# A change to a kernel

A Trainium2 kernel in raw Bass. Each change is traced through the code before it is run; then its result is given, and at the end why.

## The inputs

From the reference program:

~~~python
kernel_name = 'mk_perceiver_d1_seqx_r8_e1b402'
~~~

The reference program's inputs, by name, type and shape:

~~~text
x: float32 [4, 128, 128]
ctx_1024: float32 [4, 2048, 128]
fside_BxSxS2_0: float32 [4, 128, 2048]
mask_Bx1x1xS2_ff0: float32 [4, 1, 1, 2048]
L0_xattn_Wq: float32 [4, 128, 16, 64]
L0_xattn_Wk: float32 [4, 128, 16, 64]
L0_xattn_Wv: float32 [4, 128, 16, 64]
L0_xattn_Wo: float32 [4, 16, 64, 128]
L0_xattn_Wth: float32 [4, 1, 32]
L0_xattn_bth: float32 [4, 32]
L0_xattn_Wto: float32 [4, 32, 1]
L0_xattn_bto: float32 [4, 1]
L0_xattn_Wf1: float32 [4, 128, 512]
L0_xattn_bf1: float32 [4, 512]
L0_xattn_Wf2: float32 [4, 512, 128]
L0_xattn_bf2: float32 [4, 128]
L0_attn_Wq: float32 [16, 128, 8]
L0_attn_bq: float32 [16, 8]
L0_attn_Wk: float32 [16, 128, 8]
L0_attn_bk: float32 [16, 8]
L0_attn_Wv: float32 [16, 128, 8]
L0_attn_bv: float32 [16, 8]
L0_attn_Wo: float32 [128, 128]
L0_attn_bo: float32 [128]
L0_ffn_gate_w: float32 [8, 128]
L0_ffn_w1: float32 [8, 128, 512]
L0_ffn_b1: float32 [8, 512]
L0_ffn_w2: float32 [8, 512, 128]
L0_ffn_b2: float32 [8, 128]
~~~

## The kernel

This version passes the check below. Parts that the changes do not touch are left out, as marked.

~~~python
from contextlib import ExitStack
import concourse.bass as bass
from concourse import mybir
F32 = mybir.dt.float32
F16 = mybir.dt.float16
ALU = mybir.AluOpType
ACT = mybir.ActivationFunctionType
AX = mybir.AxisListType
B, F, D = 4, 128, 128
T = 2048
L, NH, HD = 4, 16, 64
K = 32
FILT = 512
NB = T // 128
FC = FILT // 128
STEPS = L * B
NORM_EPS = 1e-6
Q_UP = 64.0
LN_EPS = 1e-5
NE = 8
SH, SK = 16, 8
NEG = -1.0e9
LOW = -3.0e38
FIRST, MID, LAST = 0, 1, 2
SMALL = {
# ... lines 26 to 31 left out
QUERY_SLOTS = (4, 8, 12, 0)
LAST_SLOTS = 23
def snap(eng, value):
    return value if isinstance(value, int) else eng.snap(value)
def small_count(kind, s, slot, who="av"):
    def n(k, upto=99):
        return sum(1 for j, w in SMALL[k].items() if w in who and j <= upto)
    if kind == FIRST:
        return n(FIRST, slot)
    if kind == MID:
        return (s - 1) * n(MID) + (n(FIRST) + n(MID, slot))
    return n(FIRST) + (STEPS - 2) * n(MID) + n(LAST, slot)
def by_engine(kind, s, slot):
    own = [j for j in SMALL[kind] if j < slot]
    if own:
        j = max(own)
        return SMALL[kind][j], small_count(kind, s, j, SMALL[kind][j])
    if kind == FIRST:
        return None, 0
    w = SMALL[MID][15]
    return w, small_count(kind, s, -1, w)
CHUNKS_A, CHUNKS_V = 3 * NH + NH // 2, NH // 2
def chunks_a(s, slot, c):
    assert c < 3 or slot % 2 == 1
    return s * CHUNKS_A + (3 * (slot - 1) + slot // 2 + c + 1)
def chunks_v(s, slot):
    assert slot % 2 == 0
    return s * CHUNKS_V + slot // 2
def perceiver(nc, a, out):
    xq, xk, xv, xo = (a["L0_xattn_" + n] for n in ("Wq", "Wk", "Wv", "Wo"))
    score_dram = nc.dram_tensor("score_weights", (L, 128, NH, 128), F32, kind="Internal").ap()
    value_dram = nc.dram_tensor("value_weights", (L, 128, NH, 128), F32, kind="Internal").ap()
# ... lines 64 to 67 left out
    with ExitStack() as top:
        def sem(name):
            return top.enter_context(nc.semaphore(name))
        def sbuf(ctx, name, shape, dtype=F32):
            return ctx.enter_context(nc.sbuf_tensor(name, shape, dtype))
        def psum(ctx, name, shape):
            return ctx.enter_context(nc.psum_tensor(name, shape, F32))
# ... lines 75 to 86 left out
def cross_attention(nc, a, top, mem, sem, sbuf, psum, g_):
# ... lines 88 to 95 left out
    w_score = sbuf(mem, "w_score", [128, NH, 128])
    w_value = sbuf(mem, "w_value", [128, NH, 128])
    bias = sbuf(mem, "bias", [128, T])
    bias_sum = sbuf(mem, "bias_sum", [128, T])
    unit = sbuf(mem, "unit", [128, 2, T])
    mask = sbuf(mem, "mask", [128, T])
    gw_all = sbuf(mem, "gw_all", [128, L * 4 * K])
    gw_act = sbuf(mem, "gw_act", [128, 2 * K])
    gw_dve = sbuf(mem, "gw_dve", [128, K])
    gw_pool = sbuf(mem, "gw_pool", [128, 1])
    bf1_t = sbuf(mem, "bf1_t", [128, L * FC])
# ... lines 107 to 109 left out
    x_now = sbuf(mem, "x_now", [128, 128])
    unit_ready, bias_added = sem("unit_ready"), sem("bias_added")
    mask_loaded, mask_summed, mask_ready = sem("mask_loaded"), sem("mask_summed"), sem("mask_ready")
    prologue(nc, a, mem, sem, sbuf, psum, {**g_, **locals()})
    probs = sbuf(mem, "probs", [128, 2, T])
# ... lines 115 to 160 left out
    def at(s, per, off):
        return s * per + off
    def steps(eng, body):
        body(FIRST, 0)
        with eng.Fori(1, STEPS - 1) as s:
            body(MID, s)
        body(LAST, STEPS - 1)
    def slots(kind):
        return range(LAST_SLOTS if kind == LAST else NH)
    block = mem.enter_context(nc.Block())
    @block.sync
    def _(sp):
        def body(kind, s):
            if kind != FIRST:
                sp.wait_ge(small, small_count(kind, s, -1))
                lay = snap(sp, (s - 1) // B)
                sp.dma_start(wf1[:, :], a["L0_xattn_Wf1"][bass.ds(lay, 1), :, :].rearrange("l d n -> d (l n)")).then_inc(ffn_in, 16)
                sp.dma_start(wf2[:, :, :], a["L0_xattn_Wf2"][bass.ds(lay, 1), :, :].rearrange("l (c p) d -> p (l c) d", p=128)).then_inc(ffn_in, 16)
                sp.dma_start(bf2[:, :], a["L0_xattn_bf2"][bass.ds(lay, 1), :]).then_inc(ffn_in, 16)
            if kind == MID:
                sp.wait_ge(small, small_count(kind, s, 0))
                lay = snap(sp, (s + 1) // B)
                sp.dma_start(w_score[:, :, :], score_dram[bass.ds(lay, 1)].rearrange("l p n d -> p (l n) d")).then_inc(w_score_in, 16)
            if kind != LAST:
                sp.wait_ge(bias_added, at(s, K, K + 1))
                b2 = snap(sp, (s + 2) % B)
                sp.dma_start(mask[:, :], mask_dram[bass.ds(b2, 1), :].to_broadcast([128, T])).then_inc(mask_loaded, 16)
            if kind != FIRST:
                b0 = snap(sp, s % B)
                sp.wait_ge(mixing, at(s, NH, -1))
                sp.dma_start(ctx_n[:, 0:NB // 2, :], ctx_dram[bass.ds(b0, 1), :, 0:NB // 2, :].rearrange("b p k d -> p (b k) d")).then_inc(ctx_lo_in, 16)
                sp.wait_ge(mixing, at(s, NH, 0))
                sp.dma_start(ctx_n[:, NB // 2:NB, :], ctx_dram[bass.ds(b0, 1), :, NB // 2:NB, :].rearrange("b p k d -> p (b k) d")).then_inc(ctx_hi_in, 16)
                sp.wait_ge(small, small_count(kind, s, 3))
                lay = snap(sp, s // B)
                sp.dma_start(w_value[:, :, :], value_dram[bass.ds(lay, 1)].rearrange("l p n d -> p (l n) d")).then_inc(w_value_in, 16)
        steps(sp, body)
    @block.gpsimd
    def _(pool):
        def body(kind, s):
            if kind != LAST:
                n = 1 if kind == FIRST else at(s, 2, 0)
                pool.wait_ge(mom_ready, n)
                pool.tensor_tensor(sd[:, 0:1], mom[:, 0, 1:2], half[:, 0:1], ALU.pow).then_inc(sd_ready, 1)
                lay = snap(pool, ((s + 2) % STEPS) // B)
                pool.tensor_copy(gw_pool[:, :], gw_all[:, bass.ds(lay * (4 * K) + 3 * K, 1)]).then_inc(bto_here, 1)
                pool.wait_ge(bto_here, at(s, 1, 1))
                pool.wait_ge(mask_loaded, at(s, 16, 48))
                pool.tensor_tensor(mask[:, :], mask[:, :], gw_pool[:, 0:1].to_broadcast([128, T]), ALU.add).then_inc(mask_summed, 1)
                pool.wait_ge(mask_summed, at(s, 1, 3))
                pool.tensor_tensor(mask[:, :], mask[:, :], half[:, 2:3].to_broadcast([128, T]), ALU.mult).then_inc(mask_ready, 1)
            if kind != FIRST:
                n = at(s, 2, 1) if kind == MID else 2 * s
                pool.wait_ge(mom_ready, n)
                pool.tensor_tensor(sd[:, 1:2], mom[:, 1, 1:2], half[:, 0:1], ALU.pow).then_inc(sd_ready, 1)
                lay = snap(pool, (s - 1) // B)
                pool.tensor_copy(bf1_now[:, :], bf1_t[:, bass.ds(lay * FC, FC)]).then_inc(bf1_ready, 1)
            if kind == LAST:
                pool.wait_ge(mom_ready, 2 * s + 1)
                pool.tensor_tensor(sd[:, 1:2], mom[:, 1, 1:2], half[:, 0:1], ALU.pow).then_inc(sd_ready, 1)
        steps(pool, body)
    @block.tensor
    def _(pe):
        def take_small(kind, s, slot):
            who, n = by_engine(kind, s, slot)
            if who is not None:
                pe.wait_ge(small_out_a if who == "a" else small_out_v, n)
        def scores(kind, s, j):
# ... lines 229 to 282 left out
        def project(kind, s, j):
            head = j - 5
            pe.wait_ge(mix_out, at(s, NH // 2, head // 2 + 1))
            if kind != FIRST and j == 5:
                pe.wait_ge(w_value_in, at(s, 16, 0))
            for i in range(2):
                mm = pe.matmul(ps_m[:, i * 128:(i + 1) * 128], mix_t[:, i * 128:(i + 1) * 128],
                               w_value[:, (head + i) % NH, :], start=True, stop=True)
            mm.then_inc(small, 1)
        def queries(kind, s, j, group):
            if kind == MID and j == 4:
                pe.wait_ge(w_score_in, at(s, 16, 0))
            if j == 4:
                pe.wait_ge(small_out_v, small_count(kind, s, 2, "v"))
            for i in range(4):
                mm = pe.matmul(ps_m[:, i * 128:(i + 1) * 128], w_score[:, 4 * group + i, :], x_t[:, :],
                               start=True, stop=True)
            mm.then_inc(small, 1)
# ... lines 301 to 328 left out
        def body(kind, s):
            for j in slots(kind):
                if j < NH:
                    scores(kind, s, j)
                for i in range(4):
                    if (kind != FIRST or j >= 1) and j <= NH:
                        turn(kind, s, j, i)
                    if (kind != FIRST or j >= 3) and j <= NH + 2:
                        mix(kind, s, j, i)
                    if i == 1:
                        small_product(kind, s, j)
        steps(pe, body)
    @block.scalar
    def _(act):
        def unit_of(kind, s, nxt, k):
            n = at(s, K, nxt * K + k)
            bcol = snap(act, ((s + nxt) % B) * T)
            act.activation(unit[:, k % 2, :], side[:, bass.ds(bcol, T)], ACT.Relu,
                           scale=gw_act[:, k:k + 1], bias=gw_act[:, K + k:K + k + 1]).then_inc(unit_ready, 1)
        def chunk_out(kind, s, j, c, extra=()):
            for x_sem, v in extra:
                act.wait_ge(x_sem, v)
            act.wait_ge(turned, at(s, 4 * NH, 4 * (j - 1) + c + 1))
            dst = probs_t[:, ((j + 1) // 2 + 1) % 2, :].rearrange("p (k h f) -> p k h f", k=NB, h=2)
            act.activation(dst[:, 4 * c:4 * c + 4, (j + 1) % 2, :],
                           ps_t[:, c % 2, :].rearrange("p (k f) -> p k f", k=4), ACT.Copy).then_inc(turned_out_a, 1)
        def body(kind, s):
            for j in slots(kind):
                turning = (kind != FIRST or j >= 1) and j <= NH
                more = kind != LAST
                free = [(bias_added, at(s, K, K + 2 * j))] if more else []
                if turning:
                    chunk_out(kind, s, j, 0, free)
# ... lines 362 to 369 left out
                if j < NH:
                    act.wait_ge(max_ready, at(s, NH, j + 1))
                    act.activation(probs[:, j % 2, :], probs[:, j % 2, :], ACT.Exp, bias=negmax[:, j % 2:j % 2 + 1],
                                   accum_out=sums[:, j:j + 1]).then_inc(exp_ready, 1)
                if more and j == NH - 1:
                    lay = snap(act, ((s + 2) % STEPS) // B)
                    act.activation(gw_act[:, :], gw_all[:, bass.ds(lay * (4 * K), 2 * K)], ACT.Copy).then_inc(gw_act_ready, 1)
                if j in SMALL[kind] and (SMALL[kind][j] == "a" or j in QUERY_SLOTS):
                    act.wait_ge(small, small_count(kind, s, j))
                    if j in (10, 21):
                        act.wait_ge(bf1_ready, s)
                        for c in range(FC):
                            ins = act.activation(hid_t[:, c * 128:(c + 1) * 128], ps_m[:, c * 128:(c + 1) * 128],
                                                 ACT.Relu, bias=bf1_now[:, c:c + 1])
                        ins.then_inc(small_out_a, 1)
                    else:
                        group = QUERY_SLOTS.index(j)
                        act.activation(q_t[:, 0, 4 * group:4 * group + 4, :],
                                       ps_m[:, :].rearrange("p (n f) -> p n f", n=4), ACT.Copy).then_inc(upper_ready, 1)
                free = [(bias_added, at(s, K, K + 2 * j + 1))] if more else []
                if more and j == NH - 1:
                    free.append((gw_act_ready, at(s, 1, 1)))
# ... lines 392 to 397 left out
                if turning and j % 2 == 1:
                    chunk_out(kind, s, j, 3)
                if j % 2 == 0 and (kind != FIRST or j >= 4) and j <= NH + 2:
                    act.wait_ge(mixing, at(s, NH, j - 2))
                    act.activation(mix_t[:, :], ps_u[:, 0:256], ACT.Copy).then_inc(mix_out, 1)
        steps(act, body)
    @block.vector
    def _(dve):
        TOTALS = 5 + 2 * 6, 5 + 2 * 8 + 4
        def body(kind, s):
            done = [0]
            total_first, total_mid = TOTALS
            def count():
                if kind == FIRST:
                    return done[0]
                if kind == MID:
                    return (s - 1) * total_mid + (total_first + done[0])
                return total_first + (STEPS - 2) * total_mid + done[0]
            def chain(ins):
                ins.then_inc(dve_step, 1)
                done[0] += 1
                return ins
            def settle():
                dve.wait_ge(dve_step, count())
            def normalise(w, src, dst, ready):
                chain(dve.tensor_scalar(rs[:, w:w + 1], sd[:, w:w + 1], NORM_EPS, None, ALU.add))
                settle()
                chain(dve.reciprocal(rs[:, w:w + 1], rs[:, w:w + 1]))
                settle()
                dve.tensor_scalar(dst[:, :], src[:, :], mom[:, w, 0:1], rs[:, w:w + 1],
                                  ALU.subtract, ALU.mult).then_inc(ready, 1)
            def add_unit(k):
                dve.wait_ge(unit_ready, at(s, K, K + k + 1))
                dve.wait_ge(bias_added, at(s, K, K + k))
                if k == 0:
                    dve.wait_ge(mask_ready, at(s, 1, 2))
                dve.scalar_tensor_tensor(out=(bias if k == K - 1 else bias_sum)[:, :], in0=unit[:, k % 2, :],
                                         scalar=gw_dve[:, k:k + 1], in1=(mask if k == 0 else bias_sum)[:, :],
                                         op0=ALU.mult, op1=ALU.add).then_inc(bias_added, 1)
            def moments_of(w, rows, column):
                chain(dve.bn_stats(st[:, w, :], rows[:, :]))
                settle()
                dve.memset(pace[:, column:column + 1], 0.0)
                dve.bn_aggr(mom[:, w, :], st[:, w, :]).then_inc(mom_ready, 1)
            def add_head(j, i):
# ... lines 443 to 446 left out
                if i == 1:
                    dve.scalar_tensor_tensor(out=y_sum[:, :], in0=src, scalar=rsum[:, 1:2],
                                             in1=y_sum[:, :], op0=ALU.mult, op1=ALU.add).then_inc(small_out_v, 1)
                elif head == 0:
                    chain(dve.tensor_scalar(y_sum[:, :], src, rsum[:, 0:1], None, ALU.mult))
                else:
                    chain(dve.scalar_tensor_tensor(out=y_sum[:, :], in0=src, scalar=rsum[:, 0:1],
                                                   in1=y_sum[:, :], op0=ALU.mult, op1=ALU.add))
            for j in slots(kind):
                with_small = SMALL[kind].get(j) == "v"
                adds_heads = with_small and j % 2 == 1 and j < 20
                if adds_heads:
                    head = (j - 5) % NH
                    dve.wait_ge(exp_ready, at(s, NH, j - 3))
                    if j != 5 or kind != FIRST:
                        dve.wait_ge(small_out_v, small_count(kind, s, j - 1, "v"))
                    chain(dve.reciprocal(rsum[:, :], sums[:, head:head + 2]))
                if j < NH:
                    for h in range(2):
# ... lines 466 to 470 left out
                        if h == 0 and j == 0 and kind != FIRST:
                            dve.wait_ge(bias_added, at(s, K, K))
                        dve.memset(pace[:, h:h + 1], 0.0)
                        lo, hi = h * (T // 2), (h + 1) * (T // 2)
                        dve.tensor_tensor_reduce(probs[:, j % 2, lo:hi], ps_s[:, lo:hi], bias[:, lo:hi], 1.0 / Q_UP, LOW,
                                                 ALU.add, ALU.max, tops[:, h:h + 1]).then_inc(taken, 1)
                    dve.wait_ge(taken, at(s, 2 * NH, 2 * j + 2))
                    dve.tensor_scalar(negmax[:, j % 2:j % 2 + 1], tops[:, 0:1], tops[:, 1:2], -1.0,
                                      ALU.max, ALU.mult).then_inc(max_ready, 1)
                if kind != LAST and j == 0:
                    lay = snap(dve, ((s + 1) % STEPS) // B)
                    chain(dve.tensor_scalar(gw_dve[:, :], gw_all[:, bass.ds(lay * (4 * K) + 2 * K, K)], 1.0, None,
                                            ALU.mult))
                    bn = snap(dve, ((s + 1) % B) * D)
                    chain(dve.tensor_scalar(x_now[:, :], x_all[:, :, :].rearrange("p b d -> p (b d)")[:, bass.ds(bn, D)],
                                            1.0, None, ALU.mult))
                    settle()
                if kind != LAST:
# ... lines 489 to 499 left out
                elif with_small and j not in QUERY_SLOTS:
# ... lines 501 to 503 left out
                    else:
                        bp = snap(dve, ((s + (3 if j == 14 else 0)) % B) * D)
                        dve.tensor_tensor(x_all[:, :, :].rearrange("p b d -> p (b d)")[:, bass.ds(bp, D)],
                                          ps_m[:, 0:128], x_mid[:, :], ALU.add).then_inc(small_out_v, 1)
                if kind != LAST:
                    add_unit(2 * j + 1)
                if adds_heads:
                    add_head(j, 1)
                if j in (3, 19) and adds_heads:
                    dve.wait_ge(small_out_v, small_count(kind, s, j, "v"))
                    bp = snap(dve, ((s + (3 if j == 3 else 0)) % B) * D)
                    chain(dve.tensor_tensor(x_mid[:, :], x_all[:, :, :].rearrange("p b d -> p (b d)")[:, bass.ds(bp, D)],
                                            y_sum[:, :], ALU.add))
                    settle()
                    moments_of(1, x_mid, 3)
                    if j == 19:
                        dve.wait_ge(sd_ready, 2 * s + 1)
                        normalise(1, x_mid, f_n, fn_ready)
                if j % 2 == 0 and (kind != FIRST or j >= 1) and j <= NH:
                    dve.wait_ge(turned, at(s, 4 * NH, 4 * j))
                    dst = probs_t[:, ((j + 1) // 2 + 1) % 2, :].rearrange("p (k h f) -> p k h f", k=NB, h=2)
                    dve.tensor_copy(dst[:, 12:16, (j + 1) % 2, :],
                                    ps_t[:, 1, :].rearrange("p (k f) -> p k f", k=4)).then_inc(turned_out_v, 1)
                if with_small and j in QUERY_SLOTS:
                    group = QUERY_SLOTS.index(j)
                    heads = slice(4 * group, 4 * group + 4)
                    dve.wait_ge(upper_ready, at(s, 4, 1 + sorted(QUERY_SLOTS).index(j)))
                    dve.tensor_tensor(q_t[:, 1, heads, :], ps_m[:, :].rearrange("p (n f) -> p n f", n=4),
                                      q_t[:, 0, heads, :], ALU.subtract).then_inc(small_out_v, 1)
            return done[0]
        assert body(FIRST, 0) == TOTALS[0]
        with dve.Fori(1, STEPS - 1) as s:
            assert body(MID, s) == TOTALS[1]
        body(LAST, STEPS - 1)
def prologue(nc, a, mem, sem, sbuf, psum, v):
    x_all, ident, ones, half = v["x_all"], v["ident"], v["ones"], v["half"]
    stats, moments, dev, rdev = v["stats"], v["moments"], v["dev"], v["rdev"]
    ctx_t, side, ctx_n, q_t, w_score, w_value = (v[n] for n in ("ctx_t", "side", "ctx_n", "q_t", "w_score", "w_value"))
    bias, bias_sum, unit, mask, gw_all, gw_act, gw_dve, gw_pool = (
        v[n] for n in ("bias", "bias_sum", "unit", "mask", "gw_all", "gw_act", "gw_dve", "gw_pool"))
    x_t, x_n, x_now, bf1_t = v["x_t"], v["x_n"], v["x_now"], v["bf1_t"]
    unit_ready, bias_added, mask_loaded, mask_ready = (v[n] for n in ("unit_ready", "bias_added", "mask_loaded", "mask_ready"))
    mask_summed = v["mask_summed"]
    score_dram, value_dram = v["score_dram"], v["value_dram"]
    weights = [a["L0_xattn_W" + n].rearrange("l d n h -> l d (n h)") for n in "qkv"]
    wo_dram = a["L0_xattn_Wo"].rearrange("l n h d -> l (n h) d").rearrange("l (c p) d -> l p c d", p=128)
    with ExitStack() as tmp:
        raw = sbuf(tmp, "raw", [128, 2, 4 * NH * HD])
        w_t = sbuf(tmp, "w_t", [128, 3, NH // 2, 128])
        bf1_rows = sbuf(tmp, "bf1_rows", [L * FC, 128])
        ps = psum(tmp, "ps_pro", [128, 8, 512])
        filled = sem("filled")
        emptied_a, emptied_v = sem("emptied_a"), sem("emptied_v")
        x_in, gw_in, bf1_in = sem("x_in"), sem("gw_in"), sem("bf1_in")
        side_in = [sem(f"side_in{b}") for b in range(B)]
        raw_in = [sem(f"raw_in{i}") for i in range(2)]
        ctx_in = sem("ctx_in")
        merged_out = sem("score_weights_out"), sem("value_weights_out")
        consts, rows, powed, gw_own = sem("consts"), sem("rows"), sem("powed"), sem("gw_own")
        pro_gw_act = sem("pro_gw_act")
        uppers = sem("uppers")
        fills = []
        for i in range(L):
            fills += [("turn_w", i, w, c) for w in range(3) for c in range(2)]
            fills += [("turn_c", i, 0, c) for c in range(4)]
            fills += [("merge", i, w, c) for w in range(2) for c in range(4)]
        fills += [("turn_b", 0, 0, 0), ("turn_x", 0, 0, 0)] + [("query", 0, 0, c) for c in range(3)]
        where = {f: i for i, f in enumerate(fills)}
        split = [f[0] in ("turn_c", "query") for f in fills]
        by_vector = [split[i] or i % 2 == 1 for i in range(len(fills))]
        def emptied(eng, i):
            eng.wait_ge(emptied_v if by_vector[i] else emptied_a, by_vector[:i + 1].count(by_vector[i]))
        block = tmp.enter_context(nc.Block())
        @block.sync
        def _(sp):
            def store(i):
                for w, dst in enumerate((score_dram, value_dram)):
                    emptied(sp, where[("merge", i, w, 2)])
                    emptied(sp, where[("merge", i, w, 3)])
                    sp.dma_start(dst[L - 1 - i], (w_score, w_value)[w][:, :, :]).then_inc(merged_out[w], 16)
            gw = gw_all[:, :].rearrange("p (l n) -> p l n", l=L)
            for n, name in enumerate(("Wth", "bth", "Wto")):
                src = a["L0_xattn_" + name]
                if name == "Wth":
                    src = src.rearrange("l i k -> l (i k)")
                elif name == "Wto":
                    src = src.rearrange("l k i -> l (k i)")
                sp.dma_start(gw[:, :, n * K:(n + 1) * K], src.unsqueeze(0).to_broadcast([128, L, K])).then_inc(gw_in, 16)
            for l in range(L):
                sp.dma_start(gw[:, l, 3 * K:3 * K + 1], a["L0_xattn_bto"][l:l + 1, :].to_broadcast([128, 1])).then_inc(gw_in, 16)
            sp.dma_start(side[:, 0:T], v["side_dram"][0]).then_inc(side_in[0], 16)
            sp.dma_start(x_all[:, :, :], v["x_dram"]).then_inc(x_in, 16)
            sp.dma_start(mask[:, :], v["mask_dram"][0:1, :].to_broadcast([128, T])).then_inc(mask_loaded, 16)
            sp.dma_start(bf1_rows[:, :], a["L0_xattn_bf1"].rearrange("l (c p) -> (l c) p", p=128)).then_inc(bf1_in, 16)
            for i in range(L):
                lay = L - 1 - i
                if i >= 2:
                    store(i - 2)
                    sp.wait_ge(filled, where[("merge", i - 2, 1, 3)] + 1)
                for w in range(3):
                    sp.dma_start(raw[:, i % 2, w * 1024:(w + 1) * 1024], weights[w][lay]).then_inc(raw_in[i % 2], 16)
                sp.dma_start(raw[:, i % 2, 3072:4096].rearrange("p (c d) -> p c d", d=128), wo_dram[lay]).then_inc(raw_in[i % 2], 16)
                if i >= 1:
                    sp.wait_ge(filled, where[("turn_c", i - 1, 0, 3)] + 1)
                sp.dma_start(ctx_n[:, :, :], v["ctx_dram"][B - 1 - i]).then_inc(ctx_in, 16)
                if i == 1:
                    sp.wait_ge(bias_added, 1)
                    sp.dma_start(mask[:, :], v["mask_dram"][1:2, :].to_broadcast([128, T])).then_inc(mask_loaded, 16)
                    for b in range(1, B):
                        sp.dma_start(side[:, b * T:(b + 1) * T], v["side_dram"][b]).then_inc(side_in[b], 16)
            for i in (2, 3):
                store(i)
            for w in range(2):
                sp.wait_ge(merged_out[w], 16 * L)
            for b in range(2, B):
                sp.wait_ge(side_in[b], 16)
        @block.gpsimd
        def _(pool):
            pool.memset(ident[:, :], 0.0).then_inc(consts, 1)
            pool.memset(ones[:, :], 1.0).then_inc(consts, 1)
            pool.memset(half[:, 0:1], 0.5).then_inc(consts, 1)
            pool.memset(half[:, 1:2], -0.5).then_inc(consts, 1)
            pool.memset(half[:, 2:3], Q_UP).then_inc(consts, 1)
            pool.wait_ge(consts, 5)
            pool.affine_select(out=ident[:, :], in_=ident[:, :], compare_op=ALU.not_equal, fill=1.0, base=0,
                               pattern=[[-1, 128]], channel_multiplier=1).then_inc(consts, 1)
            pool.wait_ge(gw_in, 16 * (3 + L))
            def add_bto(n):
                pool.wait_ge(mask_loaded, 16 * (n + 1))
                pool.tensor_tensor(mask[:, :], mask[:, :], gw_all[:, 3 * K:3 * K + 1].to_broadcast([128, T]),
                                   ALU.add).then_inc(mask_summed, 1)
                pool.wait_ge(mask_summed, n + 1)
                pool.tensor_tensor(mask[:, :], mask[:, :], half[:, 2:3].to_broadcast([128, T]),
                                   ALU.mult).then_inc(mask_ready, 1)
            add_bto(0)
            pool.wait_ge(rows, 1)
            pool.tensor_tensor(rdev[:, :], dev[:, :], half[:, 1:2].to_broadcast([128, B]), ALU.pow).then_inc(powed, 1)
            pool.wait_ge(rows, 2)
            pool.tensor_tensor(dev[:, 0:1], moments[:, 0, 1:2], half[:, 0:1], ALU.pow).then_inc(powed, 1)
            add_bto(1)
        @block.tensor
        def _(pe):
            pe.wait_ge(consts, 6)
            for n, (what, i, w, c) in enumerate(fills):
                if n >= 8:
                    emptied(pe, n - 8)
                bank = ps[:, n % 8, :]
                if what == "turn_w":
                    if (w, c) == (0, 0):
                        pe.wait_ge(raw_in[i % 2], 64 * (i // 2 + 1))
                    for k in range(4):
                        lo = w * 1024 + (4 * c + k) * 128
                        mm = pe.transpose(bank[:, k * 128:(k + 1) * 128], raw[:, i % 2, lo:lo + 128], ident[:, :])
                elif what == "turn_c":
                    if c == 0:
                        pe.wait_ge(ctx_in, 16 * (i + 1))
                    for k in range(4):
                        mm = pe.transpose(bank[:, k * 128:(k + 1) * 128], ctx_n[:, 4 * c + k, :], ident[:, :])
                elif what == "merge":
                    if (w, c) == (0, 0):
                        for k in range(6):
                            emptied(pe, where[("turn_w", i, k // 2, k % 2)])
                    odd, part = c // 2, c % 2
                    rows_ = slice(64 * odd, 64 * odd + 64)
                    for k in range(4):
                        pair = 4 * part + k
                        if w == 0:
                            lhs, rhs = w_t[rows_, 0, pair, :], w_t[rows_, 1, pair, :]
                        else:
                            lhs = w_t[rows_, 2, pair, :]
                            rhs = raw[rows_, i % 2, 3072 + pair * 128:3072 + (pair + 1) * 128]
                        mm = pe.matmul(bank[:, k * 128:(k + 1) * 128], lhs, rhs, start=True, stop=True)
                elif what == "turn_b":
                    pe.wait_ge(bf1_in, 16)
                    mm = pe.transpose(bank[:, 0:L * FC], bf1_rows[:, :], ident[0:L * FC, 0:L * FC])
                elif what == "turn_x":
                    pe.wait_ge(rows, 3)
                    mm = pe.transpose(bank[:, 0:128], x_n[:, :], ident[:, :])
                else:
                    if c == 0:
                        emptied(pe, where[("turn_x", 0, 0, 0)])
                        emptied(pe, where[("merge", L - 1, 1, 2)])
                        emptied(pe, where[("merge", L - 1, 1, 3)])
                    for k in range(4):
                        mm = pe.matmul(bank[:, k * 128:(k + 1) * 128], w_score[:, 4 * c + k, :], x_t[:, :],
                                       start=True, stop=True)
                mm.then_inc(filled, 1)
        def empty(eng, n, vector):
            what, i, w, c = fills[n]
            bank = ps[:, n % 8, :]
            eng.wait_ge(filled, n + 1)
            scale = 1.0
            if what == "turn_w":
                if i >= 1 and (w, c) in ((0, 0), (0, 1)):
                    eng.wait_ge(filled, where[("merge", i - 1, 1, 3)] + 1)
                if w == 0:
                    scale = float(HD) ** -0.5 * Q_UP
                dst, src = w_t[:, w, 4 * c:4 * c + 4, :], bank.rearrange("p (k f) -> p k f", k=4)
            elif what == "turn_c":
                lo = (B - 1 - i) * T + c * 512
                dst, src = ctx_t[:, int(vector), lo:lo + 512], bank
                upper = ctx_t[:, 0, lo:lo + 512]
            elif what == "merge":
                if i >= 1:
                    eng.wait_ge(merged_out[w], 16 * i)
                odd, part = c // 2, c % 2
                dst = (w_score, w_value)[w][:, :, :].rearrange("p (m two) d -> p m two d", two=2)[:, 4 * part:4 * part + 4, odd, :]
                src = bank.rearrange("p (k f) -> p k f", k=4)
            elif what == "turn_b":
                dst, src = bf1_t[:, :], bank[:, 0:L * FC]
            elif what == "turn_x":
                dst, src = x_t[:, :], bank[:, 0:128]
            else:
                dst, src = q_t[:, int(vector), 4 * c:4 * c + 4, :], bank.rearrange("p (k f) -> p k f", k=4)
                upper = q_t[:, 0, 4 * c:4 * c + 4, :]
            if split[n] and vector:
                eng.wait_ge(uppers, split[:n + 1].count(True))
                eng.tensor_tensor(dst, src, upper, ALU.subtract).then_inc(emptied_v, 1)
            elif split[n]:
                eng.activation(dst, src, ACT.Copy).then_inc(uppers, 1)
            elif vector:
                eng.tensor_scalar(dst, src, scale, None, ALU.mult).then_inc(emptied_v, 1)
            else:
                eng.activation(dst, src, ACT.Copy, scale=scale).then_inc(emptied_a, 1)
        mine = ([n for n in range(len(fills)) if split[n] or not by_vector[n]],
                [n for n in range(len(fills)) if by_vector[n]])
        @block.scalar
        def _(act):
            act.wait_ge(gw_in, 16 * (3 + L))
            act.activation(gw_act[:, :], gw_all[:, 0:2 * K], ACT.Copy).then_inc(pro_gw_act, 1)
            act.wait_ge(pro_gw_act, 1)
            act.wait_ge(side_in[0], 16)
            nf = 0
            for k in range(K + 1):
                if k >= 2:
                    act.wait_ge(bias_added, k - 1)
                if k == K:
                    act.wait_ge(side_in[1], 16)
                src = side[:, (k // K) * T:(k // K + 1) * T]
                act.activation(unit[:, k % 2, :], src, ACT.Relu, scale=gw_act[:, k % K:k % K + 1],
                               bias=gw_act[:, K + k % K:K + k % K + 1]).then_inc(unit_ready, 1)
                while nf < len(mine[0]) and nf * K < (k + 1) * len(mine[0]):
                    empty(act, mine[0][nf], False)
                    nf += 1
        @block.vector
        def _(dve):
            n_own = [0]
            def own(ins):
                ins.then_inc(gw_own, 1)
                n_own[0] += 1
                dve.wait_ge(gw_own, n_own[0])
            dve.wait_ge(x_in, 16)
            for b in range(B):
                own(dve.bn_stats(stats[:, b, :], x_all[:, b, :]))
                own(dve.bn_aggr(moments[:, b, :], stats[:, b, :]))
            dve.tensor_scalar(dev[:, :], moments[:, :, 1], LN_EPS, None, ALU.add).then_inc(rows, 1)
            dve.wait_ge(gw_in, 16 * (3 + L))
            wto = gw_all[:, :].rearrange("p (l n) -> p l n", l=L)[:, :, 2 * K:3 * K]
            own(dve.tensor_scalar(wto, wto, Q_UP, None, ALU.mult))
            own(dve.tensor_copy(gw_dve[:, :], gw_all[:, 2 * K:3 * K]))
            nf = 0
            for k in range(K):
                dve.wait_ge(unit_ready, k + 1)
                if k == 0:
                    dve.wait_ge(mask_ready, 1)
                else:
                    dve.wait_ge(bias_added, k)
                dve.scalar_tensor_tensor(out=(bias if k == K - 1 else bias_sum)[:, :], in0=unit[:, k % 2, :],
                                         scalar=gw_dve[:, k:k + 1], in1=(mask if k == 0 else bias_sum)[:, :],
                                         op0=ALU.mult, op1=ALU.add).then_inc(bias_added, 1)
                if k == 1:
                    dve.wait_ge(powed, 1)
                    for b in range(B):
                        own(dve.tensor_scalar(x_all[:, b, :], x_all[:, b, :], moments[:, b, 0:1], rdev[:, b:b + 1],
                                              ALU.subtract, ALU.mult))
                    own(dve.bn_stats(stats[:, 0, :], x_all[:, 0, :]))
                    dve.bn_aggr(moments[:, 0, :], stats[:, 0, :]).then_inc(rows, 1)
                if k == 4:
                    dve.wait_ge(powed, 2)
                    dve.wait_ge(rows, 2)
                    own(dve.tensor_scalar(dev[:, 0:1], dev[:, 0:1], NORM_EPS, None, ALU.add))
                    own(dve.reciprocal(rdev[:, 0:1], dev[:, 0:1]))
                    dve.tensor_scalar(x_n[:, :], x_all[:, 0, :], moments[:, 0, 0:1], rdev[:, 0:1],
                                      ALU.subtract, ALU.mult).then_inc(rows, 1)
                while nf < len(mine[1]) and nf * K < (k + 1) * len(mine[1]):
                    empty(dve, mine[1][nf], True)
                    nf += 1
def self_attention_and_experts(nc, a, out, top, mem, sem, sbuf, psum, v):
    x_all, ident, ones, half = v["x_all"], v["ident"], v["ones"], v["half"]
    stats, moments, dev, rdev = v["stats"], v["moments"], v["dev"], v["rdev"]
    x_in0 = sbuf(mem, "x_in0", [128, B, D])
    w_q = sbuf(mem, "w_q", [128, 4, 4, 32])
    w_k = sbuf(mem, "w_k", [128, 4, 4, 32])
    w_v = sbuf(mem, "w_v", [128, SH, SK])
    w_o = sbuf(mem, "w_o", [128, 128])
    b_q = sbuf(mem, "b_q", [128, 4])
    b_k = sbuf(mem, "b_k", [128, 4])
    b_q_rows = sbuf(mem, "b_q_rows", [4, 4, 32])
    b_k_rows = sbuf(mem, "b_k_rows", [4, 4, 32])
    b_v = sbuf(mem, "b_v", [1, 128])
    b_o = sbuf(mem, "b_o", [1, 128])
    causal = sbuf(mem, "causal", [128, 128])
    gate = sbuf(mem, "gate", [NE, D])
    gate_t = sbuf(mem, "gate_t", [128, NE])
    w1 = sbuf(mem, "w1", [128, NE, FILT])
    w2 = sbuf(mem, "w2", [128, NE * FC, D])
    b1 = sbuf(mem, "b1", [NE * FC, 128])
    b1_t = sbuf(mem, "b1_t", [128, NE * FC])
    b2 = sbuf(mem, "b2", [NE, D])
    gate_w_t = sbuf(mem, "gate_w_t", [NE, B * F])
    index = sbuf(mem, "index", [128, B, NE])
    xn = sbuf(mem, "xn", [128, B, D])
    xn_t = sbuf(mem, "xn_t", [128, B * F])
    qh = sbuf(mem, "qh", [128, 4, B * F])
    kh = sbuf(mem, "kh", [128, 4, B * F])
    vh = sbuf(mem, "vh", [128, B, 128])
    att = sbuf(mem, "att", [128, 2, SH, F])
    att_t = sbuf(mem, "att_t", [128, SH, F])
    peak = sbuf(mem, "peak", [128, SH])
    negpeak = sbuf(mem, "negpeak", [128, 2, SH])
    total = sbuf(mem, "total", [128, 2, SH])
    rtotal = sbuf(mem, "rtotal", [128, SH])
    mixed = sbuf(mem, "mixed", [128, SH, SK])
    mixed_t = sbuf(mem, "mixed_t", [128, 128])
    hid = sbuf(mem, "hid", [128, 2, FC, B * F])
    y = sbuf(mem, "y", [128, B, D])
    g = {n: sbuf(mem, "gate_" + n, [128, B, NE]) for n in ("z", "p", "m", "c", "one", "two", "left", "w")}
    g1 = {n: sbuf(mem, "gcol_" + n, [128, B]) for n in ("top", "sum", "best", "pick", "second", "pick2")}
    ps_a = psum(mem, "ps_a", [128, 4, 512])
    ps_b = psum(mem, "ps_b", [128, 4, 512])
    x_in, att_in, moe_in = sem("x0_in"), sem("att_in"), sem("moe_in")
    zeroed, masked = sem("zeroed"), sem("masked")
    ve_step, dev_in, powed2 = sem("ve_step"), sem("dev_in"), sem("powed2")
    first_norm, rows_n = sem("first_norm"), sem("rows_n")
# ... lines 838 to 847 left out
    def _(sp):
        sp.dma_start(x_in0[:, :, :], v["x_dram"]).then_inc(x_in, 16)
        sp.dma_start(gate[:, :], a["L0_ffn_gate_w"]).then_inc(att_in, 16)
        sp.dma_start(b1[:, :], a["L0_ffn_b1"].rearrange("e (c p) -> (e c) p", p=128)).then_inc(att_in, 16)
        sp.dma_start(w_v[:, :, :], a["L0_attn_Wv"].rearrange("h d k -> d h k")).then_inc(att_in, 16)
        sp.dma_start(w_o[:, :], a["L0_attn_Wo"]).then_inc(att_in, 16)
        sp.dma_start(b_v[:, :], a["L0_attn_bv"].rearrange("(o h) k -> o (h k)", o=1)).then_inc(att_in, 16)
        sp.dma_start(b_o[:, :], a["L0_attn_bo"].rearrange("(o n) -> o n", o=1)).then_inc(att_in, 16)
        sp.wait_ge(zeroed, 4)
        for w, b, n in ((w_q, b_q_rows, "q"), (w_k, b_k_rows, "k")):
            for c in range(4):
                sp.dma_start(w[:, c, :, 0:SK], a["L0_attn_W" + n][4 * c:4 * c + 4].rearrange("h d k -> d h k")).then_inc(att_in, 16)
            sp.dma_start(b[:, :, 0:SK], a["L0_attn_b" + n].rearrange("(c j) k -> c j k", j=4)).then_inc(att_in, 16)
        for e in range(NE):
            sp.dma_start(w1[:, e, :], a["L0_ffn_w1"][e]).then_inc(moe_in, 16)
            sp.dma_start(w2[:, e * FC:(e + 1) * FC, :], a["L0_ffn_w2"][e].rearrange("(c p) d -> p c d", p=128)).then_inc(moe_in, 16)
        sp.dma_start(b2[:, :], a["L0_ffn_b2"]).then_inc(moe_in, 16)
        sp.wait_ge(y_out, NE)
        sp.dma_start(out.rearrange("b f d -> f b d"), y[:, :, :]).then_inc(stored, 16)
        sp.wait_ge(stored, 16)
    ATT_IN = 16 * (6 + 2 * 5)
    @block.gpsimd
    def _(pool):
        for t in (w_q, w_k):
            pool.memset(t[:, :, :, :], 0.0).then_inc(zeroed, 1)
        for t in (b_q_rows, b_k_rows):
            pool.memset(t[:, :, :], 0.0).then_inc(zeroed, 1)
        pool.memset(causal[:, :], 0.0).then_inc(masked, 1)
        pool.wait_ge(masked, 1)
        pool.affine_select(out=causal[:, :], in_=causal[:, :], compare_op=ALU.is_ge, fill=NEG, base=0,
                           pattern=[[-1, 128]], channel_multiplier=1).then_inc(masked, 1)
        for e in range(NE):
            pool.memset(index[:, :, e], float(e)).then_inc(masked, 1)
        for n in range(3):
            pool.wait_ge(dev_in, n + 1)
            pool.tensor_tensor(rdev[:, :], dev[:, :], half[:, (n > 0):(n > 0) + 1].to_broadcast([128, B]),
                               ALU.pow).then_inc(powed2, 1)
# ... lines 885 to 914 left out
        def logits(b):
            if b >= 1:
                pe.wait_ge(s_taken, b)
            for c in range(4):
                for j in range(4):
                    r = slice(32 * j, 32 * j + 32)
                    mm = pe.matmul(ps_a[:, j, c * 128:(c + 1) * 128], qh[r, c, b * 128:(b + 1) * 128],
                                   kh[r, c, b * 128:(b + 1) * 128], start=True, stop=True)
            mm.then_inc(s_ready, 1)
# ... lines 924 to 955 left out
        def hidden(e):
            for c in range(FC):
                n = e * FC + c
                if n >= FC:
                    pe.wait_ge(h_out, n - FC + 1)
                pe.matmul(ps_a[:, c, :], w1[:, e, c * 128:(c + 1) * 128], xn_t[:, :],
                          start=True, stop=True).then_inc(h_ready, 1)
# ... lines 963 to 987 left out
    def _(act):
        n = 0
        act.wait_ge(bt_out, 4)
        for w in range(2):
            for c in range(4):
                act.wait_ge(pa, n + 2)
                act.activation((qh, kh)[w][:, c, :], ps_a[:, 1 + n % 3, :], ACT.Identity,
                               bias=(b_q, b_k)[w][:, c:c + 1]).then_inc(pa_out_a, 1)
                n += 1
        def exponentials(b):
            act.wait_ge(s_shift, b + 1)
            for h in range(SH):
                ins = act.activation(att[:, b % 2, h, :], att[:, b % 2, h, :], ACT.Exp, bias=negpeak[:, b % 2, h:h + 1],
                                     accum_out=total[:, b % 2, h:h + 1])
            ins.then_inc(s_exp, 1)
        exponentials(0)
        exponentials(1)
        for b in range(B):
            act.wait_ge(t_ready, b + 1)
            act.activation(att_t[:, :, :].rearrange("p (a b) f -> p a (b f)", a=4), ps_b[:, :, :], ACT.Copy).then_inc(t_out, 1)
            if b + 2 < B:
                exponentials(b + 2)
        act.wait_ge(gshift, 1)
        act.activation(g["p"][:, :, :], g["z"][:, :, :], ACT.Exp).then_inc(gexp, 1)
        for e in range(NE):
            for c in range(FC):
                n = e * FC + c
                act.wait_ge(h_ready, n + 1)
                if e >= 2:
                    act.wait_ge(y_ready, e - 1)
                act.activation(hid[:, e % 2, c, :], ps_a[:, c, :], ACT.Silu, bias=b1_t[:, n:n + 1]).then_inc(h_out, 1)
    @block.vector
    def _(dve):
        n_own = [0]
        def own(ins):
            ins.then_inc(ve_step, 1)
            n_own[0] += 1
            dve.wait_ge(ve_step, n_own[0])
        def row_moments(b):
            own(dve.bn_stats(stats[:, b, :], x_all[:, b, :]))
            own(dve.bn_aggr(moments[:, b, :], stats[:, b, :]))
        def normalise(ready):
            for b in range(B):
                dve.tensor_scalar(xn[:, b, :], x_all[:, b, :], moments[:, b, 0:1], rdev[:, b:b + 1],
                                  ALU.subtract, ALU.mult).then_inc(ready, 1)
        for b in range(B):
            row_moments(b)
        dve.tensor_copy(dev[:, :], moments[:, :, 1]).then_inc(dev_in, 1)
        dve.wait_ge(powed2, 1)
        own(dve.tensor_scalar(rdev[:, :], rdev[:, :], NORM_EPS, None, ALU.add))
        own(dve.reciprocal(rdev[:, :], rdev[:, :]))
        normalise(first_norm)
        dve.wait_ge(first_norm, B)
        dve.wait_ge(x_in, 16)
        own(dve.tensor_tensor(x_all[:, :, :], xn[:, :, :], x_in0[:, :, :], ALU.add))
        for b in range(B):
            row_moments(b)
        dve.tensor_scalar(dev[:, :], moments[:, :, 1], LN_EPS, None, ALU.add).then_inc(dev_in, 1)
        dve.wait_ge(powed2, 2)
        normalise(rows_n)
# ... lines 1048 to 1057 left out
        def maxima(b):
            dve.wait_ge(s_ready, b + 1)
            if b >= 2:
                dve.wait_ge(t_ready, b - 1)
            lg = att[:, b % 2, :, :]
            dve.scalar_tensor_tensor(out=lg, in0=ps_a[:, :, :].rearrange("p a (c f) -> p (a c) f", c=4),
                                     scalar=float(SK) ** -0.5,
                                     in1=causal[:, :].unsqueeze(1).to_broadcast([128, SH, F]),
                                     op0=ALU.mult, op1=ALU.add).then_inc(s_taken, 1)
            dve.wait_ge(s_taken, b + 1)
            own(dve.tensor_reduce(peak[:, :], lg, AX.X, ALU.max))
            dve.tensor_scalar(negpeak[:, b % 2, :], peak[:, :], -1.0, None, ALU.mult).then_inc(s_shift, 1)
        maxima(0)
        dve.wait_ge(s_shift, 1)
        maxima(1)
        for b in range(B):
# ... lines 1074 to 1080 left out
            dve.tensor_tensor(mixed[:, :, :], ps_b[:, 0, 0:128].rearrange("p (h k) -> p h k", k=SK),
                              rtotal[:, :].unsqueeze(2).to_broadcast([128, SH, SK]), ALU.mult).then_inc(c_out, 1)
            dve.wait_ge(ct_ready, b + 1)
            dve.tensor_copy(mixed_t[:, :], ps_b[:, 1, 0:128]).then_inc(ct_out, 1)
            dve.wait_ge(o_ready, b + 1)
            dve.tensor_tensor(x_all[:, b, :], ps_b[:, 2, 0:128], x_all[:, b, :], ALU.add).then_inc(o_out, 1)
            dve.wait_ge(o_out, b + 1)
            row_moments(b)
        dve.tensor_scalar(dev[:, :], moments[:, :, 1], LN_EPS, None, ALU.add).then_inc(dev_in, 1)
        dve.wait_ge(powed2, 3)
        normalise(rows_n)
        dve.wait_ge(x_t2, 1)
        dve.tensor_copy(xn_t[:, :], ps_a[:, 0, :]).then_inc(x_t2_out, 1)
        def col(n):
            return g1[n][:, :].unsqueeze(2).to_broadcast([128, B, NE])
# ... lines 1096 to 1099 left out
        dve.wait_ge(gexp, 1)
        own(dve.tensor_reduce(g1["sum"][:, :], g["p"][:, :, :], AX.X, ALU.add))
        own(dve.reciprocal(g1["sum"][:, :], g1["sum"][:, :]))
        own(dve.tensor_tensor(g["left"][:, :, :], g["p"][:, :, :], col("sum"), ALU.mult))
        own(dve.tensor_copy(g["p"][:, :, :], g["left"][:, :, :]))
        for pick in ("one", "two"):
            own(dve.tensor_reduce(g1["best"][:, :], g["left"][:, :, :], AX.X, ALU.max))
            own(dve.tensor_tensor(g["m"][:, :, :], g["left"][:, :, :], col("best"), ALU.is_lt))
            own(dve.scalar_tensor_tensor(out=g["c"][:, :, :], in0=g["m"][:, :, :], scalar=float(NE),
                                         in1=index[:, :, :], op0=ALU.mult, op1=ALU.add))
            own(dve.tensor_reduce(g1["pick"][:, :], g["c"][:, :, :], AX.X, ALU.min))
            own(dve.tensor_tensor(g[pick][:, :, :], index[:, :, :], col("pick"), ALU.is_equal))
            if pick == "one":
                own(dve.scalar_tensor_tensor(out=g["left"][:, :, :], in0=g["one"][:, :, :], scalar=-2.0,
                                             in1=g["left"][:, :, :], op0=ALU.mult, op1=ALU.add))
        own(dve.tensor_tensor(g["one"][:, :, :], g["one"][:, :, :], g["two"][:, :, :], ALU.add))
        dve.tensor_tensor(g["w"][:, :, :], g["one"][:, :, :], g["p"][:, :, :], ALU.mult).then_inc(w_ready, 1)
        dve.wait_ge(w_ready, 1)
        for e in range(NE):
# ... lines 1119 to 1121 left out
            if e == 6:
                dve.wait_ge(bias_ready, 1)
                dve.wait_ge(y_out, e)
                own(dve.tensor_tensor(y[:, :, :].rearrange("p b d -> p (b d)"), ps_b[:, 2, :],
                                      y[:, :, :].rearrange("p b d -> p (b d)"), ALU.add))
            dve.wait_ge(y_ready, e + 1)
            if e:
                dve.wait_ge(y_out, e)
            for b in range(B):
                ins = dve.scalar_tensor_tensor(out=y[:, b, :], in0=ps_b[:, e % 2, b * 128:(b + 1) * 128],
                                               scalar=g["w"][:, b, e:e + 1], in1=(y if e else x_all)[:, b, :],
                                               op0=ALU.mult, op1=ALU.add)
            ins.then_inc(y_out, 1)
_INS = ["x", "ctx_1024", "fside_BxSxS2_0", "mask_Bx1x1xS2_ff0"] + \
# ... lines 1136 to 1138 left out
def kernel(**inputs):
# ... lines 1140 to 1144 left out
    for name in _INS:
        array = np.ascontiguousarray(inputs[name])
        arrays["in_" + name] = array
        aps[name] = nc.dram_tensor("in_" + name, array.shape, mybir.dt.from_np(array.dtype), kind="ExternalInput").ap()
    out = nc.dram_tensor("out", (B, F, D), F32, kind="ExternalOutput").ap()
# ... lines 1150 to 1153 left out
~~~

## The check

Each version is built for the chip and then run in the instruction-level simulator with its race detector on. The run must end, and the outputs must be finite and agree with the reference within bounds. A version can fail by a data race, a semaphore race, a deadlock, NaN or inf, wrong values, a read of memory that it has not written, or a refusal by the build. The simulator fills memory that was never written with NaN and refuses most reads of bytes that still belong to an earlier tile. The race detector takes semaphore waits and drains, with what follows from them, as order. Queue order serves between TensorE's matmuls and transposes, except in the row-tile case below; on another engine it does not order a compute instruction's write after an earlier compute instruction's read, whatever the distance. It also counts as data races, when nothing orders them, two engines on one PSUM bank and 32-partition quadrant, reads included; two matmuls from different row tiles of one tiling mode into one bank and quadrant; and two Pool instructions in which different Q7 cores both read or both write the same 16 partitions, the cores being counted from each operand's start partition. A wait on an engine's compute instruction covers its earlier compute instructions. Most reads of SBUF or PSUM bytes last written under another tensor's name are refused, padding included.

## Change 1, to the kernel above

~~~diff
--- before.py
+++ after.py
@@ -561,6 +561,7 @@
         merged_out = sem("score_weights_out"), sem("value_weights_out")
         consts, rows, powed, gw_own = sem("consts"), sem("rows"), sem("powed"), sem("gw_own")
         pro_gw_act = sem("pro_gw_act")
+        mask_used = sem("mask_used")
         uppers = sem("uppers")
         fills = []
         for i in range(L):
@@ -570,7 +571,7 @@
         fills += [("turn_b", 0, 0, 0), ("turn_x", 0, 0, 0)] + [("query", 0, 0, c) for c in range(3)]
         where = {f: i for i, f in enumerate(fills)}
         split = [f[0] in ("turn_c", "query") for f in fills]
-        by_vector = [split[i] or i % 2 == 1 for i in range(len(fills))]
+        by_vector = [split[i] or i % 5 == 1 for i in range(len(fills))]
         def emptied(eng, i):
             eng.wait_ge(emptied_v if by_vector[i] else emptied_a, by_vector[:i + 1].count(by_vector[i]))
         block = tmp.enter_context(nc.Block())
@@ -578,8 +579,8 @@
         def _(sp):
             def store(i):
                 for w, dst in enumerate((score_dram, value_dram)):
-                    emptied(sp, where[("merge", i, w, 2)])
-                    emptied(sp, where[("merge", i, w, 3)])
+                    for c in range(4):
+                        emptied(sp, where[("merge", i, w, c)])
                     sp.dma_start(dst[L - 1 - i], (w_score, w_value)[w][:, :, :]).then_inc(merged_out[w], 16)
             gw = gw_all[:, :].rearrange("p (l n) -> p l n", l=L)
             for n, name in enumerate(("Wth", "bth", "Wto")):
@@ -607,7 +608,7 @@
                     sp.wait_ge(filled, where[("turn_c", i - 1, 0, 3)] + 1)
                 sp.dma_start(ctx_n[:, :, :], v["ctx_dram"][B - 1 - i]).then_inc(ctx_in, 16)
                 if i == 1:
-                    sp.wait_ge(bias_added, 1)
+                    sp.wait_ge(mask_used, 1)
                     sp.dma_start(mask[:, :], v["mask_dram"][1:2, :].to_broadcast([128, T])).then_inc(mask_loaded, 16)
                     for b in range(1, B):
                         sp.dma_start(side[:, b * T:(b + 1) * T], v["side_dram"][b]).then_inc(side_in[b], 16)
@@ -682,8 +683,8 @@
                 else:
                     if c == 0:
                         emptied(pe, where[("turn_x", 0, 0, 0)])
-                        emptied(pe, where[("merge", L - 1, 1, 2)])
-                        emptied(pe, where[("merge", L - 1, 1, 3)])
+                        for k in range(4):
+                            emptied(pe, where[("merge", L - 1, 0, k)])
                     for k in range(4):
                         mm = pe.matmul(bank[:, k * 128:(k + 1) * 128], w_score[:, 4 * c + k, :], x_t[:, :],
                                        start=True, stop=True)
@@ -742,7 +743,7 @@
                 src = side[:, (k // K) * T:(k // K + 1) * T]
                 act.activation(unit[:, k % 2, :], src, ACT.Relu, scale=gw_act[:, k % K:k % K + 1],
                                bias=gw_act[:, K + k % K:K + k % K + 1]).then_inc(unit_ready, 1)
-                while nf < len(mine[0]) and nf * K < (k + 1) * len(mine[0]):
+                while nf < len(mine[0]) and nf * (K - 4) < (k - 3) * len(mine[0]):
                     empty(act, mine[0][nf], False)
                     nf += 1
         @block.vector
@@ -765,12 +766,17 @@
             for k in range(K):
                 dve.wait_ge(unit_ready, k + 1)
                 if k == 0:
-                    dve.wait_ge(mask_ready, 1)
+                    dve.tensor_scalar(bias_sum[:, :], unit[:, 0, :], gw_dve[:, 0:1], None, ALU.mult).then_inc(bias_added, 1)
                 else:
                     dve.wait_ge(bias_added, k)
-                dve.scalar_tensor_tensor(out=(bias if k == K - 1 else bias_sum)[:, :], in0=unit[:, k % 2, :],
-                                         scalar=gw_dve[:, k:k + 1], in1=(mask if k == 0 else bias_sum)[:, :],
-                                         op0=ALU.mult, op1=ALU.add).then_inc(bias_added, 1)
+                    dve.scalar_tensor_tensor(out=(bias if k == K - 1 else bias_sum)[:, :], in0=unit[:, k % 2, :],
+                                             scalar=gw_dve[:, k:k + 1], in1=bias_sum[:, :],
+                                             op0=ALU.mult, op1=ALU.add).then_inc(bias_added, 1)
+                if k == 4:
+                    dve.wait_ge(mask_ready, 1)
+                    dve.wait_ge(bias_added, k + 1)
+                    dve.tensor_tensor(bias_sum[:, :], bias_sum[:, :], mask[:, :], ALU.add).then_inc(mask_used, 1)
+                    dve.wait_ge(mask_used, 1)
                 if k == 1:
                     dve.wait_ge(powed, 1)
                     for b in range(B):
@@ -785,7 +791,7 @@
                     own(dve.reciprocal(rdev[:, 0:1], dev[:, 0:1]))
                     dve.tensor_scalar(x_n[:, :], x_all[:, 0, :], moments[:, 0, 0:1], rdev[:, 0:1],
                                       ALU.subtract, ALU.mult).then_inc(rows, 1)
-                while nf < len(mine[1]) and nf * K < (k + 1) * len(mine[1]):
+                while nf < len(mine[1]) and nf * (K - 4) < (k - 3) * len(mine[1]):
                     empty(dve, mine[1][nf], True)
                     nf += 1
 def self_attention_and_experts(nc, a, out, top, mem, sem, sbuf, psum, v):
~~~

### Trace

1. Hunks in diff order.
- `mask_used`: a new semaphore in the prologue.
- `by_vector`: `i % 2 == 1` becomes `i % 5 == 1`, so which of ACT and DVE empties each PSUM fill changes; touches `emptied_a`, `emptied_v`, `mine`.
- `store`: waits for all four merges of each w instead of c = 2, 3.
- SP at i == 1: waits `mask_used` 1 instead of `bias_added` 1 before reloading `mask`.
- PE query at c == 0: waits for merges (L-1, 0, 0..3) instead of (L-1, 1, 2) and (L-1, 1, 3).
- ACT and DVE pacing: `nf * (K - 4) < (k - 3) * len(mine)`.
- DVE: k = 0 becomes a `tensor_scalar` multiply without the mask; at k == 4 a `tensor_tensor` adds `mask` into `bias_sum`.

2. Fill table. Each i has 6 turn_w, 4 turn_c and 8 merge, so 18 fills, 72 in all; turn_b is 72, turn_x 73, queries 74 to 76. Vector list (31): 1, 6-9, 11, 16, 21, 24-27, 31, 36, 41-46, 51, 56, 60-63, 66, 71, 74-76. ACT's list is everything except the non-split vector ones (1, 11, 16, 21, 31, 36, 41, 46, 51, 56, 66, 71), so 65. `emptied` counts `by_vector[:i + 1]`, so counts follow the new table; `emptied_v` comes only from DVE and `emptied_a` only from ACT, each in list order.

3. Do all fills get emptied? With K - 4 = 28: at k = 3 the test is 0 < 0, nothing. At k = 4, ACT does 3 (0 < 65, 28 < 65, 56 < 65) and DVE does 2 (0 < 31, 28 < 31). At k = 31 the test is nf * 28 < 28 * len, so both lists finish. ACT's extra k = 32 adds nothing.

4. Is a w_t overwrite unguarded? The explicit wait applies only when `(w, c) in ((0, 0), (0, 1))`. For i = 1 these are fills 18 and 19, both ACT now; DVE's first w_t write is fill 21 without that wait. However, `eng.wait_ge(filled, n + 1)` demands 22, and merge (0,1,3) is fill 17, counted at 18. The Trainium skill's tensor page says matmuls complete in program order, so every earlier merge read of w_t is finished. For i = 2 DVE's fills 36 and 41, and for i = 3 fill 56, are likewise after fills 35 and 53. Closed by the `filled` wait.

5. Are merges ready to read w_t? PE at (w, c) == (0, 0) calls `emptied` on all six turn_w fills; e.g. for i = 1, 18-20, 22, 23 via ACT and 21 via DVE. Closed.

6. PSUM banks. `emptied(pe, n - 8)` guards bank n % 8. For split fills ACT reads, increments `uppers`, DVE waits `uppers` for that count and then reads and increments `emptied_v`; so the vector count covers both readers. ACT and DVE otherwise read different fills, at most 7 apart among live ones, hence different banks.

7. Does the new pacing deadlock? Write m = k - 3. ACT at unit k waits `bias_added` k - 1, so with DVE stopped in its empties of k, ACT may run through k + 2. DVE may run through its empties of k once ACT has issued unit k.
- DVE blocked: m = 1 does fills 1 and 6; fill 6 needs ACT's upper of 6, and ACT through m = 3 has 7 items, up to fill 7. m = 8 does 24; ACT through m = 10 has 24 items, up to 27. m = 10 does 26 and 27; ACT reaches 32. m = 14 does 42; ACT reaches 44. m = 19 does 51 and 56, needing ACT up to 48; ACT reaches 58. m = 20 does 60; ACT reaches 61. m = 21 does 61; ACT reaches 63. m = 26 does 74; ACT reaches 76.
- ACT blocked: m = 4 reaches fill 10, needing vector fill 1, done at m = 1. m = 11 reaches 29, needing 21 (DVE at m = 11 is at 31). m = 17 reaches 48, needing 36 and 41; DVE is at 45. m = 19 reaches 53, needing 45; DVE is at 56. m = 24 reaches 65, needing 56; DVE is at 66. m = 27 reaches 74, needing 66, done at m = 24.
Since every fill need points to an equal or lower index and both lists ascend, no cycle is left.

8. SP in the cycle? At i == 1 it waits `filled` 10 (fill 9 needs fills 0 and 1 emptied, k = 4), then `mask_used`, signalled by DVE at k = 4 before its empties. That needs `mask_ready` 1, from the mask load issued early and `add_bto(0)`. Then store(0) at i = 2 needs merges 10-17, whose vector members 11 and 16 are done at m = 5 and 6; ACT's first `merged_out` wait is fill 28 at m = 11. store(1) needs 31 (m = 11); the first user is 46 at m = 18. store(2) needs 46 and 51 (m = 18, 19); the first users are fill 64 for ACT at m = 24 and 66 for DVE at m = 24. No cycle.

9. Are stores complete? Merges for w = 0 at i = 0 are 10-13, with 11 on DVE and the rest on ACT; all four are waited. For w = 1, 14-17, with 16 on DVE. With only c = 2, 3 some vector writes (11) would be missed; the new loop covers every one.

10. Query reads. `w_score[:, 4 * c + k, :]` is written by merges with w = 0: fills 64-67, 66 by DVE. All are waited. x_t is fill 73, 73 % 5 = 3, so ACT now writes it by `ACT.Copy` with scale 1.0, and `emptied` looks up `emptied_a`. turn_x needs `rows` 3, given at k = 4 on DVE. Closed.

11. The mask. DVE k = 0: `bias_sum` = unit * gw, `bias_added` 1; k = 1 waits 1, and so on; k = 4 gives 5. The block waits `bias_added` k + 1 = 5, adds in place, increments `mask_used`, then waits it, so k = 5 (which also waits `bias_added` 5) reads the sum with the mask. The reload of `mask` waits `mask_used` 1, after the read; `add_bto(1)` waits `mask_loaded` 32. `mask_ready` 1 cannot be met by the second product in place of the first, as both are Pool's in order. Is the value kept? The mask enters once with its Q_UP scale, only in another order of the sum.

12. Counts and unit slots. `bias_added` still ends at 32, one per k, as the main loop's `at(s, K, K)` supposes. ACT rewrites unit[k % 2] after `bias_added` k - 1, which covers add k - 2, k = 0 included. The new `tensor_scalar` uses a per-partition scalar with None, a form present in `own(dve.tensor_scalar(...))`-style lines with fp32 SBUF operands; `gw_dve` was written under `own`, so it is settled. All inputs start at partition 0, so no quadrant mismatch arises.

13. Neighbours at k = 4: `powed` 2 follows `rows` 2 from k = 1, independent of the new block. Pool reaches it after `add_bto(0)` and before `add_bto(1)`. No loop.

14. Weighing. The riskiest new access is DVE's write of w_t at fill 21 without the explicit merge wait; `eng.wait_ge(filled, n + 1)` closes it. The next is the reload of `mask`, closed by `sp.wait_ge(mask_used, 1)`. The partly omitted main loop is unaffected in its counts. The forecast is that this version passes.

Verdict before the run: it passes the check (chance of passing: 94 in 100).

### Result

The version passed the check.

## Why change 1 passed

A near version failed with a data race:

~~~text
RaceCondition: Single-core race (core 0)
READ(w_score) without proper synchronization with prior op WRITE(w_score) which is DVE instruction #36, but this READ is only synchronized with DVE instructions through #31. The current op is SDMA packets on HWDGE queue of SP (qSPDynamicHW) engines 0,1,2,3,4,5,6,7,8,9,10,11,12,13,14,15 (#25 on engine 0).
[cut]
~~~

From that version to this one:

~~~diff
--- before.py
+++ after.py
@@ -580,6 +580,6 @@
             def store(i):
                 for w, dst in enumerate((score_dram, value_dram)):
-                    emptied(sp, where[("merge", i, w, 2)])
-                    emptied(sp, where[("merge", i, w, 3)])
+                    for c in range(4):
+                        emptied(sp, where[("merge", i, w, c)])
                     sp.dma_start(dst[L - 1 - i], (w_score, w_value)[w][:, :, :]).then_inc(merged_out[w], 16)
             gw = gw_all[:, :].rearrange("p (l n) -> p l n", l=L)
@@ -684,6 +684,6 @@
                     if c == 0:
                         emptied(pe, where[("turn_x", 0, 0, 0)])
-                        emptied(pe, where[("merge", L - 1, 1, 2)])
-                        emptied(pe, where[("merge", L - 1, 1, 3)])
+                        for k in range(4):
+                            emptied(pe, where[("merge", L - 1, 0, k)])
                     for k in range(4):
                         mm = pe.matmul(bank[:, k * 128:(k + 1) * 128], w_score[:, 4 * c + k, :], x_t[:, :],
~~~

The easiest place to break is `store`, because `i % 5 == 1` hands merge fills unevenly to ACT and DVE.

Loop index i = 0 fills `w_score` with fills 10 to 13. Only 11 (c = 1) is emptied by DVE; 10, 12 and 13 are ACT's. `emptied` waits on one engine's count, which covers that engine's earlier instructions and what that engine had itself waited for, no more. Waits for c = 2 and 3 are therefore both `emptied_a` waits and order nothing DVE wrote in fill 11. `for c in range(4):` adds the `emptied_v` wait.

The near version kept the two waits, and the message names that kind of pair: an SP-queue DMA reading `w_score` against a DVE write. It is the store of index 0: counting SP's printed DMAs from 0 makes its first `w_score` store #25, and counting DVE's printed instructions from 1, waits left out, makes fill 11 #36 and the add of k = 6 #31, the last that ACT waits for before it empties fill 13. By the same table the `w_score` store of index 2 also lacked a wait for DVE's fill 46, as did its `w_value` store for fill 51 (not run).

In the original kernel, `i % 2 == 1` put c = 2 and c = 3 on different engines, so two waits covered both engines. The deciding rule, that a wait on an engine's compute instruction covers that engine's earlier compute instructions and what that engine had waited for, but no other work of another engine, is the check's and agrees with the message. The simulator pass settles nothing about the chip.

The trace in hindsight. The forecast was right. Step 9 decided it: with waits for c = 2, 3 only, "some vector writes (11) would be missed", which is the near version's kind of race.

Step 7 is false in "m = 17 reaches 48": ceil(65 * 17 / 28) = 40 ACT items, and eight vector-only fills lie below, so ACT reaches 47.

Step 8 is false in "the first user is 46 at m = 18": ACT's fill 47, also a merge of index 2, waits `merged_out[0]` at m = 17. Store 1's last member, ACT's fill 35, falls at m = 13, so the absence of a cycle stands.

Step 12 is false in the form it cites: the printed `own(dve.tensor_scalar(...))` lines with `None` take an immediate, and a per-partition scalar with `None` is printed only in `add_head`, under `chain`. The run shows that the build takes the new line.

The run ending settles the deadlock question of steps 7 and 8 in the simulator.

To carry over. When work is redistributed between two engines that signal on separate counters, list for every consumer which engine now writes each piece, and check that its waits include the last piece from each engine.
